# A change to a kernel

A Trainium2 kernel in raw Bass. Each change is traced through the code before it is run; then its result is given, and at the end why.

## The inputs

The reference program's inputs, by name, type and shape:

~~~text
x: float32 [8, 128, 512]
itok_B_0_7: int32 [8]
itok_B_0_2: int32 [8]
L0_cond_W: float32 [512, 512]
L0_cond_Wr: float32 [8, 512]
L0_cond_A: float32 [8, 16, 512]
L0_cond_B: float32 [8, 512, 16]
L0_attn_in_proj_w: float32 [18560, 512]
L0_attn_conv_w: float32 [10240, 1, 4]
L0_attn_conv_b: float32 [10240]
L0_attn_dt_bias: float32 [128]
L0_attn_A_log: float32 [128]
L0_attn_D: float32 [128]
L0_attn_norm_weight: float32 [8192]
L0_attn_out_proj_w: float32 [512, 8192]
L0_cond2_W: float32 [512, 512]
L0_cond2_lora_A: float32 [5, 512, 32]
L0_cond2_lora_B_w: float32 [512, 32]
L0_ffn_rmsnorm_weight: float32 [512]
L0_ffn_Wg: float32 [1376, 512]
L0_ffn_Wu: float32 [1376, 512]
L0_ffn_Wd: float32 [512, 1376]
~~~

## The kernel

This version passes the check below. Parts that the changes do not touch are left out, as marked.

~~~python
import concourse.bass as bass
from concourse import mybir
from contextlib import ExitStack
F32 = mybir.dt.float32
F32R = mybir.dt.float32r
BF16 = mybir.dt.bfloat16
I32 = mybir.dt.int32
ALU = mybir.AluOpType
ACT = mybir.ActivationFunctionType
AX = mybir.AxisListType
P = 128
NB, SEQ, DM = 8, 128, 512
TOK = NB * SEQ
HALF = TOK // 2
KT = DM // P
NH, HP = 128, 64
NG, NS = 8, 128
INTER = NH * HP
CT = INTER // P
GT = CT // NG
TAPS = 4
PAD = TAPS - 1
NCONV = 2 * NG + CT
NW = 1 + 2 * NG + 2 * CT
NE, RC = 8, 16
NL, RL = 5, 32
FF = 1376
FT = (FF + P - 1) // P
FP = FT * P
FR = FF - (FT - 1) * P
GU = 4 * (NG - 2)
DT = DM // P
CHUNKS = [(0, 512), (512, 512), (1024, FF - 1024)]
QMAX = 127.0
ROUND = 12582912.0
ROUTE_DIFF = 15
DT_SP, DT_PARTS = 9, 15
COND_LOADS = 16 * 9
NORM_STEPS, H_STEPS = 6, 4
FFN_LOADS = 16 * 11
WQ = 4
BURSTS = {0: 0, 4: 1}
DVE_TURN = (1, 2, 5, 6)
def cut(start, size):
    return slice(start, start + size) if isinstance(start, int) else bass.ds(start, size)
def need(eng, sem, count):
    if isinstance(count, int) and count <= 0:
        return
    eng.wait_ge(sem, count)
def build(nc, x_tok, x_t, lang_ids, label_ids, cond_wt, cond_rt, cond_at, cond_bt, in_w, conv_w, conv_b,
          dt_bias, a_log, d_col, norm_col, out_wt, cond2_wt, lora_at, lora_bt, rms_w, w_gate_up, w_down, out):
    ctx = ExitStack()
    with ctx:
        place = [(nc.sbuf_base + 63) // 64 * 64]
        def room(nbytes):
            at = place[0]
            place[0] += (nbytes + 31) // 32 * 32
            assert place[0] <= nc.sbuf_usable_end, place[0]
            return at
        def sb(name, shape, dt, at=None):
            size = 2 if dt == BF16 else 4
            for n in shape[1:]:
                size *= n
            return nc.alloc_sbuf_tensor_at(name, shape, dt, offset=room(size) if at is None else at)
        def sem(name):
            return ctx.enter_context(nc.semaphore(name))
# ... lines 67 to 87 left out
        G = sb("G", [P, NG, NB, SEQ], F32)
# ... lines 89 to 111 left out
        X = sb("X", [P, NB, P], F32)
        at_lm = room(8 * TOK)
        LM = sb("LM", [P, 2, TOK], F32, at_lm)
# ... lines 115 to 121 left out
        xT = sb("xT", [P, KT, TOK], F32, at_xg)
# ... lines 123 to 125 left out
        crt = sb("crt", [P, KT, NE], F32, at_xg + 4 * KT * (TOK + DM + P) + 4 * DM)
# ... lines 127 to 138 left out
        au, ex, lg, u = (sb(n, [P, TOK], F32, at_xg + 4 * TOK * i) for i, n in enumerate(["au", "ex", "lg", "u"]))
        one_e, back, inv, zero = (sb(n, [P, TOK], F32, at_xg + 4 * TOK * (4 + i))
                                  for i, n in enumerate(["one_e", "back", "inv", "zero"]))
        sp = sb("sp", [P, TOK], F32, at_lm)
        xa = sb("xa", [P, TOK], F32, at_lm + 4 * TOK)
        parts = sb("parts", [P, 3, TOK], BF16, at_wo)
        hpar = sb("hpar", [P, 4], F32, at_s + 4 * NB * 14)
# ... lines 146 to 151 left out
        def fb(name, shape, dt):
            size = 2 if dt == BF16 else 4
            for n in shape[1:]:
                size *= n
            at_f[0] += size
            return sb(name, shape, dt, at_f[0] - size)
# ... lines 158 to 184 left out
        gu_dram = nc.dram_tensor("gu_dram", [P, GU, KT, P], BF16).ap()
        wd_dram = nc.dram_tensor("wd_dram", [P, FT, DM], BF16).ap()
        ws_dram = nc.dram_tensor("ws_dram", [GU + DT, P], F32).ap()
        seg_rows = nc.dram_tensor("seg_rows", [3, NH, TOK], BF16).ap()
        psA = ctx.enter_context(nc.psum_tensor("psA", [P, TOK], F32))
        psB = ctx.enter_context(nc.psum_tensor("psB", [P, TOK], F32))
        psC = ctx.enter_context(nc.psum_tensor("psC", [P, TOK], F32))
        psX = ctx.enter_context(nc.psum_tensor("psX", [P, HALF], F32))
        psO = ctx.enter_context(nc.psum_tensor("psO", [P, HALF], F32))
        conv_ps = [psA, psB]
        tail_ps = [psX[:]] + [ps[:, half * HALF:(half + 1) * HALF] for ps in (psA, psB, psC) for half in range(2)]
        cond_loaded, par_loaded, acc_loaded = sem("cond_loaded"), sem("par_loaded"), sem("acc_loaded")
        w_loaded = [sem("w_loaded0"), sem("w_loaded1")]
        wo_loaded = [sem("wo_loaded0"), sem("wo_loaded1")]
        rows_loaded, rows_kept, seg_stored = sem("rows_loaded"), sem("rows_kept"), sem("seg_stored")
        consts = sem("consts")
        dve_consts = sem("dve_consts")
        logits_done, route = sem("logits_done"), sem("route")
        route_exp, gexp_done = sem("route_exp"), sem("gexp_done")
        low_done, gt_done, gt_copied, hg_done = sem("low_done"), sem("gt_done"), sem("gt_copied"), sem("hg_done")
        h_done, h_hi_done, h_lo_done = sem("h_done"), sem("h_hi_done"), sem("h_lo_done")
        dt_done, dt_act, dt_dve, dtT_done, dts_done = (sem("dt_done"), sem("dt_act"), sem("dt_dve"), sem("dtT_done"),
                                                       sem("dts_done"))
        w_hi_done, w_lo_done = sem("w_hi_done"), sem("w_lo_done")
# ... lines 209 to 235 left out
        def _(sp_):
            def load_w(w, slot):
                need(sp_, w_lo_done, w - 1)
                sp_.dma_start(w_raw[slot][:], in_w[cut(w, 1)].rearrange("a p k c -> (a p) k c")).then_inc(w_loaded[slot], 16)
            def load_wo(v, slot):
                need(sp_, wo_lo_done, v - 1)
                sp_.dma_start(wo_raw[slot][:], out_wt[cut(v * P, P)]).then_inc(wo_loaded[slot], 16)
            def load_rows(g):
                need(sp_, rows_kept, g)
                for r in range(3):
                    sp_.dma_start(rows_next[2 * GT * r:2 * GT * (r + 1), :], seg_rows[r, cut(2 * GT * g, 2 * GT), :]
                                  ).then_inc(rows_loaded, 16)
            for k in range(KT):
                sp_.dma_start(xT[:, k, :], x_t[k * P:(k + 1) * P, :]).then_inc(cond_loaded, 16)
            sp_.dma_start(crt[:], cond_rt.rearrange("(k p) e -> p k e", p=P)).then_inc(cond_loaded, 16)
            sp_.dma_start(idi[:], lang_ids.rearrange("(a n) -> a n", a=1).to_broadcast([P, NB])).then_inc(cond_loaded, 16)
            sp_.dma_start(cat_[:], cond_at.rearrange("(k p) e -> p k e", p=P)).then_inc(cond_loaded, 16)
            sp_.dma_start(cwt[:], cond_wt.rearrange("(k p) e -> p k e", p=P)).then_inc(cond_loaded, 16)
            sp_.dma_start(cbt[:], cond_bt).then_inc(cond_loaded, 16)
            sp_.dma_start(lab_i[:], label_ids.rearrange("(a n) -> a n", a=1).to_broadcast([P, NB])).then_inc(par_loaded, 16)
            load_w(0, 0)
            load_w(1, 1)
            sp_.dma_start(hpar[:, 0:1], dt_bias.rearrange("(h a) -> h a", a=1)).then_inc(par_loaded, 16)
            sp_.dma_start(hpar[:, 1:2], a_log.rearrange("(h a) -> h a", a=1)).then_inc(par_loaded, 16)
            sp_.dma_start(cw[:], conv_w).then_inc(par_loaded, 16)
            sp_.dma_start(cb[:], conv_b).then_inc(par_loaded, 16)
            sp_.dma_start(dcol[:], d_col).then_inc(par_loaded, 16)
            sp_.dma_start(ncol[:], norm_col).then_inc(par_loaded, 16)
            sp_.dma_start(acc[:], x_tok.rearrange("b s d -> s b d")).then_inc(acc_loaded, 16)
            for w in range(2, 6):
                load_w(w, w % 2)
            def wd_tile(m):
                sp_.dma_start(wd_raw[:], w_down[cut(m * P, P)]).then_inc(wd_loaded, 16)
            def wd_store(m):
                need(sp_, wdt_done, 2 * m + 2)
                sp_.dma_start(wd_dram[:, :, cut(m * P, P)], wd_t[:]).then_inc(turned_stored, 16)
            sp_.wait_ge(dt_dve, DT_PARTS)
            wd_tile(0)
            for r in range(3):
                sp_.dma_start(seg_rows[r], parts[:, r, :]).then_inc(seg_stored, 16)
            for w in range(6, 9):
                load_w(w, w % 2)
            for m in range(DT):
                if m + 1 < DT:
                    need(sp_, wd_rounded, 2 * m + 2)
                    wd_tile(m + 1)
                load_w(2 * m + 9, 1)
                load_w(2 * m + 10, 0)
                wd_store(m)
            for w in range(2 * DT + 9, 22):
                load_w(w, w % 2)
            sp_.wait_ge(seg_stored, 48)
            load_rows(0)
            def group(g, first, last):
                for c in range(GT):
                    n = GT * g + c
                    if not last and c == GT - 1:
                        if not first:
                            need(sp_, gu_rounded, 2 * 4 * g)
# ... lines 295 to 324 left out
            sp_.wait_ge(gate_ready, CT)
            sp_.wait_ge(turned_stored, 16 * (DT + GU))
            sp_.wait_ge(ws_stored, 16)
            sp_.dma_start(c2wt[:], cond2_wt.rearrange("(k p) e -> p k e", p=P)).then_inc(ffn_loaded, 16)
# ... lines 329 to 345 left out
        def _(pool):
# ... lines 347 to 358 left out
            def low_part(w, slot):
                need(pool, w_hi_done, w + 1)
                nc.gpsimd.tensor_tensor(w_lo[slot][:], w_raw[slot][:], w_hi[slot][:].bitcast(F32),
                                        ALU.subtract).then_inc(w_lo_done, 1)
            for w in range(4):
                low_part(w, w % 2)
# ... lines 365 to 367 left out
            def group(g, first, last):
                for c in range(GT + (1 if last else 0)):
                    n = GT * g + c
                    if not (first and c == 0):
# ... lines 372 to 376 left out
                        else:
                            need(pool, sq_steps, base + 2 * tile - 1)
                            nc.gpsimd.tensor_tensor(sq[:], xg[:, tile, :], xg[:, tile, :], ALU.mult).then_inc(sq_steps, 1)
                            need(pool, sq_steps, base + 2 * tile)
                            nc.gpsimd.tensor_tensor(sqsum[:], sqsum[:], sq[:], ALU.add).then_inc(sq_steps, 1)
                    if not first and c == 0 or c == GT:
                        gp = g if c == 0 else g + 1
# ... lines 384 to 394 left out
            def root(t):
                need(pool, norm_steps, NORM_STEPS * t + 1)
                nc.gpsimd.tensor_tensor(fst[:, 2:3], fst[:, 1:2], r_col[:, NB:NB + 1], ALU.pow).then_inc(rmsf_done, 1)
# ... lines 398 to 400 left out
        def _(act):
            def split_w(slot, pair):
                need(act, w_loaded[slot], 16 * pair + 16)
                nc.scalar.activation(w_hi[slot][:], w_raw[slot][:], ACT.Copy).then_inc(w_hi_done, 1)
            def conv_in(q, i, ps, used):
                need(act, conv_ready, q + 1)
                need(act, conv_taps, PAD * (q + 1 - used))
                nc.scalar.activation(pre[i][:, :, PAD:PAD + SEQ], ps[:].rearrange("p (b l) -> p b l", b=NB),
                                     ACT.Copy).then_inc(conv_evac, 1)
                need(act, conv_done, q + 1 - used)
                nc.scalar.activation(cv[i][:], ps[:], ACT.Identity, bias=cb[:, cut(q, 1)],
                                     scale=cw[:, cut(q, 1), PAD]).then_inc(conv_evac, 1)
# ... lines 413 to 422 left out
            act.wait_ge(par_loaded, 16 * 7)
            nc.scalar.activation(hpar[:, 2:3], hpar[:, 1:2], ACT.Exp).then_inc(dt_act, 1)
            act.wait_ge(dt_done, 1)
            nc.scalar.activation(au[:], psA[:], ACT.Abs, bias=hpar[:, 0:1]).then_inc(dt_act, 1)
            act.wait_ge(dt_act, 2)
            nc.scalar.activation(ex[:], au[:], ACT.Exp, scale=-1.0).then_inc(dt_act, 1)
            act.wait_ge(dt_act, 3)
            act.wait_ge(dve_consts, 2)
            nc.scalar.activation(lg[:], ex[:], ACT.Ln, bias=ones[:, 0:1]).then_inc(dt_act, 1)
            split_w(0, 1)
            def rounding(x, q, inv_, steps, first, rounded, at, part):
                if part == 0:
                    need(act, steps, first)
                    nc.scalar.activation(x, x, ACT.Copy, scale=inv_, bias=ROUND).then_inc(rounded, 1)
                else:
                    need(act, rounded, at + 1)
                    nc.scalar.activation(q, x, ACT.Copy, bias=-ROUND).then_inc(rounded, 1)
            def wd_round(m, part):
                if part and (not isinstance(m, int) or m):
                    need(act, wdt_ready, 2 * m)
                rounding(wd_raw[:], wd_q[:], wstat[:, 1:2], wd_steps, WQ * (m + 1), wd_rounded, 2 * m, part)
            def bc_group(g, m=None):
                for i in range(2):
                    q = 2 * g + i
                    conv_in(q, i, conv_ps[i], 2)
                    split_w((i + 1) % 2, g + 1 + i)
                    if m is not None:
                        wd_round(m, i)
                    act.wait_ge(conv_taps, PAD * (q + 1))
                    need(act, g_ready, g)
                    nc.scalar.activation(hs[i][:], cv[i][:], ACT.Silu).then_inc(conv_done, 1)
            for g in range(2):
                bc_group(g)
            bc_group(2, 0)
            with act.Fori(3, DT + 2) as g:
                bc_group(g, g - 2)
            with act.Fori(DT + 2, NG) as g:
                bc_group(g)
            conv_in(2 * NG, 0, psA, 2)
            split_w(1, 9)
            act.wait_ge(conv_taps, PAD * (2 * NG + 1))
            act.wait_ge(g_ready, NG)
            nc.scalar.activation(hs[0][:], cv[0][:], ACT.Silu).then_inc(conv_done, 1)
            def keep_rows(g):
                need(act, rows_loaded, 48 * (g + 1))
                need(act, seg_ready, 4 * GT * g)
                nc.scalar.activation(rows[:], rows_next[:], ACT.Copy).then_inc(rows_kept, 1)
            def out_high(v, slot, i, to=wo_hi):
                need(act, wo_loaded[slot], 8 * (v - slot) + 16)
                if to is wo_hi:
                    need(act, o_ready, 2 * (v - i))
                nc.scalar.activation(to[:, i, :], wo_raw[slot][:], ACT.Identity,
                                     scale=ncol[:, cut(v, 1)]).then_inc(wo_hi_done, 1)
            def gu_round(i, part):
                rounding(gu_raw[:], gu_q[:], wstat[:, 1:2], gu_steps, WQ * (i + 1), gu_rounded, 2 * i, part)
            def xg_high(gp, half, t, close=False):
                need(act, xg_done, GT * gp + 4 + 4 * half)
                u_ = 2 * NB * gp + NB * half + t
                if t >= 2 or close:
                    need(act, o_ready, u_ - 1)
                nc.scalar.activation(xh[t % 2][:], xg[:, 4 * half:4 * half + 4, t * P:(t + 1) * P],
                                     ACT.Copy).then_inc(xh_done, 1)
# ... lines 485 to 538 left out
            def copy_x(t):
                nc.scalar.activation(x1s[:], acc[:, cut(t, 1), :].rearrange("p a d -> p (a d)"), ACT.Copy).then_inc(x1s_done, 1)
            def x_turned(t):
                need(act, x1t_ready, t + 1)
                if not isinstance(t, int) or t:
                    need(act, x2_ready, t)
                nc.scalar.activation(x1t[:].rearrange("p k c -> p (k c)"), psX[:], ACT.Copy).then_inc(x1t_done, 1)
            def low_turned(t):
                need(act, lowt_ready, t + 1)
                nc.scalar.activation(lowt[:], psO[0:RL, 256:256 + P], ACT.Copy, scale=0.5).then_inc(lowt_done, 1)
            def mean_squared(t):
                need(act, x2_ready, t + 1)
                nc.scalar.activation(sqx[:], psC[:, 0:DM], ACT.Square, accum_out=fst[:, 0:1]).then_inc(ssqf_done, 1)
            def norm_round(t):
                for part in range(2):
                    rounding(x3[:], q1[:], fst[:, 4:5], norm_steps, NORM_STEPS * (t + 1), norm_rounded, 2 * t, part)
# ... lines 555 to 586 left out
        def _(dve):
            V = nc.vector
# ... lines 589 to 592 left out
            dve.wait_ge(consts, 7)
            V.tensor_tensor(pick[:], ident[0:48, 0:16], ident[0:48, 16:32], ALU.add).then_inc(dve_consts, 1)
            for b in range(HALF // SEQ):
                last = V.tensor_tensor(keep_gt[:, b * SEQ:(b + 1) * SEQ], keep_ge[:], ident[:], ALU.subtract)
            last.then_inc(dve_consts, 1)
            dve.wait_ge(dve_consts, 4)
            V.tensor_tensor(pick[:], pick[:], ident[0:48, 32:48], ALU.add).then_inc(dve_consts, 1)
            V.tensor_copy(ident_b[:], ident[:]).then_inc(dve_consts, 1)
            count = [0]
            def step(ins):
                count[0] += 1
                ins.then_inc(route, 1)
                dve.wait_ge(route, count[0])
            S, T = small, stat
            wide = lambda a: a.unsqueeze(2).to_broadcast([P, NB, NE])
            over = lambda a: a.unsqueeze(1).to_broadcast([P, NB, NE])
            dve.wait_ge(cond_loaded, COND_LOADS)
            step(V.tensor_copy(T["id"][:], idi[:]))
            step(V.tensor_tensor(S["eq"][:], wide(T["id"][:]), over(ramp[:]), ALU.is_equal))
            dve.wait_ge(logits_done, 1)
            step(V.scalar_tensor_tensor(S["logit"][:], S["eq"][:], 5.0,
                                        psX[:, 0:NB * NE].rearrange("p (b e) -> p b e", b=NB), ALU.mult, ALU.add))
            def best(src, mx, key, one):
                step(V.tensor_reduce(T[mx][:], src[:], AX.X, ALU.max))
                step(V.tensor_tensor(S["eq"][:], src[:], wide(T[mx][:]), ALU.is_equal))
                step(V.tensor_tensor(S["key"][:], S["eq"][:], over(down[:]), ALU.mult))
                step(V.tensor_reduce(T[key][:], S["key"][:], AX.X, ALU.max))
                step(V.tensor_tensor(S[one][:], S["key"][:], wide(T[key][:]), ALU.is_equal))
# ... lines 621 to 642 left out
            for o, ps in enumerate((psB, psC, psA, psB)):
                dve.wait_ge(h_hi_done, o + 1)
                V.tensor_tensor(h_lo[:, o, :], ps[:], h_hi[:, o, :].bitcast(F32), ALU.subtract).then_inc(h_lo_done, 1)
            def scales(x, stats, scale, steps, first, kept=None, after=False):
                big, inv_ = stats
                todo = [lambda: V.tensor_reduce(big, x, AX.X, ALU.max, apply_absolute_value=True),
                        lambda: V.tensor_scalar(scale, big, 1.0 / QMAX, 1e-8, ALU.mult, ALU.max)]
                if kept is not None:
                    todo += [lambda: V.tensor_copy(kept, scale)]
                todo += [lambda: V.reciprocal(inv_, scale)]
                for i, make in enumerate(todo):
                    if i or after:
                        need(dve, steps, first + i)
                    make().then_inc(steps, 1)
            def clipped(to, ps):
                return V.tensor_scalar(to, ps[:].bitcast(BF16)[:, 0:to.shape[-1]], QMAX, -QMAX, ALU.min, ALU.max)
            dt_count = [0]
            def dt_step(ins):
                dt_count[0] += 1
                ins.then_inc(dt_dve, 1)
                dve.wait_ge(dt_dve, dt_count[0])
            dve.wait_ge(par_loaded, 16 * 7)
            dve.wait_ge(dt_act, 2)
            dt_step(V.tensor_scalar(u[:], psA[:], hpar[:, 0:1], 0.0, ALU.add, ALU.max))
            dve.wait_ge(dt_act, 3)
            dt_step(V.tensor_scalar(one_e[:], ex[:], 1.0, None, ALU.add))
            dt_step(V.tensor_scalar(back[:], one_e[:], -1.0, 1e-30, ALU.add, ALU.max))
            dt_step(V.reciprocal(inv[:], back[:]))
            dt_step(V.tensor_tensor(inv[:], inv[:], ex[:], ALU.mult))
            dt_step(V.scalar_tensor_tensor(zero[:], one_e[:], 1.0, ex[:], ALU.is_equal, ALU.mult))
            dve.wait_ge(dt_act, 4)
            dt_step(V.tensor_tensor(inv[:], inv[:], lg[:], ALU.mult))
            dt_step(V.tensor_tensor(zero[:], zero[:], u[:], ALU.add))
            dt_step(V.tensor_tensor(sp[:], zero[:], inv[:], ALU.add))
            assert dt_count[0] == DT_SP
            dt_step(V.tensor_scalar(hpar[:, 3:4], hpar[:, 2:3], -1.0, None, ALU.mult))
            dt_step(V.tensor_scalar(xa[:], sp[:], hpar[:, 3:4], None, ALU.mult))
            dt_step(V.tensor_copy(parts[:, 0, :], xa[:]))
            dt_step(V.tensor_tensor(xa[:], xa[:], parts[:, 0, :], ALU.subtract))
            dt_step(V.tensor_copy(parts[:, 1, :], xa[:]))
            dt_step(V.tensor_tensor(parts[:, 2, :], xa[:], parts[:, 1, :], ALU.subtract))
            assert dt_count[0] == DT_PARTS
            def tap(q, i, k):
                need(dve, conv_evac, 2 * q + 2)
                if k < PAD - 1:
                    need(dve, conv_taps, PAD * q + PAD - 1 - k)
                out_ = cv[i][:].rearrange("p (b l) -> p b l", b=NB)
                V.scalar_tensor_tensor(out_, pre[i][:, :, k:k + SEQ], cw[:, cut(q, 1), k], out_, ALU.mult,
                                       ALU.add).then_inc(conv_taps, 1)
            def mask_g(g):
                need(dve, g_ready, g + 1)
                V.tensor_tensor(G[:, cut(g, 1), :, :].rearrange("p a b l -> p (a b) l"),
                                psC[:].rearrange("p (b l) -> p b l", b=NB),
                                keep_ge[:].unsqueeze(1).to_broadcast([P, NB, SEQ]), ALU.mult).then_inc(g_done, 1)
            for i in range(2):
                for k in (2, 1, 0):
                    tap(i, i, k)
            def bc_group(g):
                for i in range(2):
                    for k in (2, 1, 0):
                        tap(2 * g + i, i, k)
                mask_g(g - 1)
            def wd_scales(m):
                dve.wait_ge(wd_loaded, 16 * (m + 1))
                need(dve, wd_rounded, 2 * m)
                scales(wd_raw[:], (wstat[:, 0:1], wstat[:, 1:2]), wstat[:, 2:3], wd_steps, WQ * m,
                         ws[:, cut(GU + m, 1)])
            def wd_turned(m):
                for i, (ps, a, b) in enumerate(((psX, 0, 8), (psO, 8, FT))):
                    need(dve, wdt_ready, 2 * m + i + 1)
                    if i == 0:
                        need(dve, turned_stored, 16 * m)
                    clipped(wd_t[:, a:b, :].rearrange("p b c -> p (b c)"), ps).then_inc(wdt_done, 1)
            bc_group(1)
            wd_scales(0)
            bc_group(2)
            wd_turned(0)
            wd_scales(1)
            with dve.Fori(3, DT + 1) as g:
                bc_group(g)
                wd_turned(g - 2)
                wd_scales(g - 1)
            step(V.tensor_copy(lab_f[:], lab_i[:]))
            for lab in range(NL):
                last = V.tensor_scalar(label_sel[:, :, lab], lab_f[:], float(lab), None, ALU.is_equal)
            last.then_inc(dve_consts, 1)
            bc_group(DT + 1)
            wd_turned(DT - 1)
            with dve.Fori(DT + 2, NG) as g:
                bc_group(g)
            for half, ps in enumerate((psX, psO)):
                dve.wait_ge(dtT_done, half + 1)
                V.tensor_copy(dts[:, 4 * half:4 * half + 4, :], ps[:].rearrange("p (b h) -> p b h", b=4)).then_inc(dts_done, 1)
            for k in (2, 1, 0):
                tap(2 * NG, 0, k)
            mask_g(NG - 1)
            dve.wait_ge(acc_loaded, 16)
            def finish(m, tile):
                need(dve, y_ready, m + 1)
                V.scalar_tensor_tensor(hs[tile % 2][:], hs[tile % 2][:], dcol[:, cut(m, 1)], psC[:], ALU.mult,
                                       ALU.add).then_inc(y_done, 1)
                need(dve, y_done, m + 1)
                need(dve, gate_done, m + 1)
                V.tensor_tensor(xg[:, tile, :], hs[tile % 2][:], gate[:], ALU.mult).then_inc(xg_done, 1)
            def scan(n, k):
                need(dve, seg_ready, 4 * n + k + 1)
                need(dve, y_ready, n)
                V.tensor_tensor_scan(LM[:, k // 2, (k % 2) * HALF:(k % 2 + 1) * HALF], psX[:], keep_gt[:], 0.0,
                                     ALU.add, ALU.mult).then_inc(scan_done, 1)
            def xg_low(gp, half, t):
                u_ = 2 * NB * gp + NB * half + t
                need(dve, xh_done, u_ + 1)
                V.tensor_tensor(xl[t % 2][:], xg[:, 4 * half:4 * half + 4, t * P:(t + 1) * P],
                                xh[t % 2][:].bitcast(F32), ALU.subtract).then_inc(xl_done, 1)
            def add_out(gp, half, t, ps):
                u_ = 2 * NB * gp + NB * half + t
                need(dve, rms_done, gp + 1)
                need(dve, o_ready, u_ + 1)
                V.scalar_tensor_tensor(acc[:, t, :], ps, r_col[:, 2 * NB + t:2 * NB + t + 1], acc[:, t, :],
                                       ALU.mult, ALU.add).then_inc(acc_done, 1)
            def out_low(v, i, high=wo_hi, low=wo_lo):
                need(dve, wo_hi_done, v + 1)
                V.scalar_tensor_tensor(low[:, i, :], wo_raw[i % 2][:], ncol[:, cut(v, 1)], high[:, i, :].bitcast(F32),
                                       ALU.mult, ALU.subtract).then_inc(wo_lo_done, 1)
            def variance(gp):
                need(dve, ssq_ready, gp + 1)
                V.tensor_scalar(r_col[:, 0:NB], psO[:, 0:NB], 1.0 / (GT * P), 1e-5, ALU.mult, ALU.add).then_inc(var_done, 1)
            def drain_burst(gp, half):
                for t in range(NB):
                    add_out(gp, half, t, (psX, psO)[t % 2][:])
                    if t + 2 < NB:
                        xg_low(gp, half, t + 2)
# ... lines 775 to 846 left out
            def low_part(t):
                need(dve, lowf_ready, t + 1)
                V.tensor_tensor(lowm[:], psO[:, 0:NL * RL].rearrange("p (a r) -> p a r", a=NL),
                                label_sel[:, cut(t, 1), :].rearrange("p a l -> p (a l)").unsqueeze(2).to_broadcast([P, NL, RL]),
                                ALU.mult).then_inc(low_steps, 1)
                dve.wait_ge(low_steps, 2 * t + 1)
                V.tensor_reduce(low[:], lowm[:].rearrange("p a r -> p r a"), AX.X, ALU.add).then_inc(low_steps, 1)
            def mean_square(t):
                need(dve, ssqf_done, t + 1)
                V.tensor_scalar(fst[:, 1:2], fst[:, 0:1], 1.0 / DM, 1e-6, ALU.mult, ALU.add).then_inc(norm_steps, 1)
            def normed(t):
                need(dve, rmsf_done, t + 1)
                V.scalar_tensor_tensor(x3[:], psC[:, 0:DM], fst[:, 2:3], rms_s[:], ALU.mult, ALU.mult).then_inc(norm_steps, 1)
                scales(x3[:], (fst[:, 3:4], fst[:, 4:5]), fst[:, 5:6], norm_steps, NORM_STEPS * t + 2,
                       xscale[:, cut(t, 1)], after=True)
            def norm_turned(t):
                need(dve, q1t_ready, t + 1)
                clipped(q1t[:].rearrange("p k c -> p (k c)"), psX).then_inc(q1t_done, 1)
            def h_turned(t):
                for i, (ps, a, b) in enumerate(((psX, 0, 8), (psO, 8, FT))):
                    need(dve, q2t_ready, 2 * t + i + 1)
                    clipped(q2t[:, a:b, :].rearrange("p b c -> p (b c)"), ps).then_inc(q2t_done, 1)
            def finish_tile(t):
                need(dve, down_ready, t + 1)
                V.scalar_tensor_tensor(of[:], psC[:, DM:2 * DM], hscale[:, cut(t, 1)], wd_s[:], ALU.mult, ALU.mult
                                       ).then_inc(out_steps, 1)
                need(dve, out_steps, 2 * t + 1)
                tile = acc[:, cut(t, 1), :].rearrange("p a d -> p (a d)")
                V.tensor_tensor(tile, tile, of[:], ALU.add).then_inc(out_steps, 1)
            def ffn(t):
                fixed = isinstance(t, int)
# ... lines 878 to 916 left out
            finish_tile(NB - 1)
        @block.tensor
        def _(pe):
            M = nc.tensor.matmul
            def half_of(ps, half):
                return ps[:, half * HALF:(half + 1) * HALF]
            pe.wait_ge(cond_loaded, COND_LOADS)
            for t in range(NB):
                for k in range(KT):
                    last = M(psX[:, t * NE:(t + 1) * NE], xT[:, k, t * P:(t + 1) * P], crt[:, k, :],
                             start=k == 0, stop=k == KT - 1)
            last.then_inc(logits_done, 1)
            for half in range(2):
                for k in range(KT):
                    last = M(half_of(psA, half), cat_[:, k, :], half_of(xT[:, k, :], half), start=k == 0, stop=k == KT - 1)
            last.then_inc(low_done, 1)
            def base(o, ps):
                for half in range(2):
                    for k in range(KT):
                        M(half_of(ps, half), cwt[:, k, o * P:(o + 1) * P], half_of(xT[:, k, :], half), start=k == 0, stop=False)
            def lora(o, ps):
                for half in range(2):
                    pe.wait_ge(hg_done, half + 1)
                    last = M(half_of(ps, half), cbt[:, o * P:(o + 1) * P], half_of(Hg, half), start=False, stop=True)
                last.then_inc(h_done, 1)
# ... lines 942 to 958 left out
            pe.wait_ge(h_lo_done, KT)
            def project(w, slot, ps, ready, between=None):
                need(pe, w_lo_done, w + 1)
                for half in range(2):
                    for k in range(KT):
                        M(half_of(ps, half), w_hi[slot][:, k, :], half_of(h_hi[:, k, :], half), start=k == 0, stop=False)
                        M(half_of(ps, half), w_hi[slot][:, k, :], half_of(h_lo[:, k, :], half), start=False, stop=False)
                        last = M(half_of(ps, half), w_lo[slot][:, k, :], half_of(h_hi[:, k, :], half), start=False,
                                 stop=k == KT - 1)
                    if half == 0 and between:
                        between()
                last.then_inc(ready, 1)
            project(0, 0, psA, dt_done)
            pe.wait_ge(dt_act, 2)
            pe.wait_ge(dt_dve, 1)
            def gram(g):
                need(pe, conv_done, 2 * g + 2)
                need(pe, g_done, g)
                for b in range(NB):
                    last = M(psC[:, b * SEQ:(b + 1) * SEQ], hs[0][:, b * SEQ:(b + 1) * SEQ], hs[1][:, b * SEQ:(b + 1) * SEQ],
                             start=True, stop=True)
                last.then_inc(g_ready, 1)
            for i in range(2):
                project(1 + i, (1 + i) % 2, conv_ps[i], conv_ready)
            def bc_group(g):
                for i in range(2):
                    need(pe, conv_evac, 4 * g + 2 * i - 2)
                    project(2 * g + 1 + i, (1 + i) % 2, conv_ps[i], conv_ready)
                gram(g - 1)
            def turn_wd(m):
                need(pe, wd_rounded, 2 * m + 2)
                need(pe, wdt_done, 2 * m)
                for i, (ps, a, b) in enumerate(((psX, 0, 8), (psO, 8, FT))):
                    for k in range(a, b):
                        last = nc.tensor.transpose(ps[:].bitcast(BF16)[:, (k - a) * P:(k - a + 1) * P],
                                                   wd_q[:, k * P:(k + 1) * P], ident_b[:])
                    last.then_inc(wdt_ready, 1)
            bc_group(1)
            bc_group(2)
            pe.wait_ge(dve_consts, 6)
            turn_wd(0)
            with pe.Fori(3, DT + 2) as g:
                bc_group(g)
                turn_wd(g - 2)
            with pe.Fori(DT + 2, NG) as g:
                bc_group(g)
            pe.wait_ge(dt_dve, DT_SP)
            pe.wait_ge(wdt_done, 2 * DT)
            for b in range(NB):
                ps = (psX, psO)[b // 4]
                last = nc.tensor.transpose(ps[:, (b % 4) * P:(b % 4 + 1) * P], sp[:, b * SEQ:(b + 1) * SEQ], ident[:])
                if b % 4 == 3:
                    last.then_inc(dtT_done, 1)
            pe.wait_ge(conv_evac, 4 * NG - 2)
            project(17, 1, psA, conv_ready)
            gram(NG - 1)
            pe.wait_ge(dts_done, 2)
            pe.wait_ge(dve_consts, 5)
            pe.wait_ge(g_done, NG)
            def spread(g, c, k):
                if k == 0 and c == 0:
                    need(pe, rows_kept, g + 1)
                need(pe, scan_done, 4 * (GT * g + c) + k)
                M(psX[:], pick[:, 2 * c + k // 2:2 * c + k // 2 + 1].to_broadcast([6 * GT, P]),
                  half_of(rows, k % 2), start=True, stop=True).then_inc(seg_ready, 1)
# ... lines 1024 to 1059 left out
            def sum_squares(gp):
                need(pe, sq_steps, (2 * GT - 1) * (gp + 1))
                for t in range(NB):
                    last = M(psO[:, t:t + 1], sqsum[:, t * P:(t + 1) * P], ones[:, 0:1], start=True, stop=True)
                last.then_inc(ssq_ready, 1)
# ... lines 1065 to 1117 left out
            def turn_x(t):
                need(pe, x1s_done, t + 1)
                if not isinstance(t, int) or t >= 2:
                    need(pe, q1t_done, t - 1)
                for k in range(KT):
                    last = nc.tensor.transpose(psX[:, k * P:(k + 1) * P], x1s[:, k * P:(k + 1) * P], ident[:])
                last.then_inc(x1t_ready, 1)
            def adapt_base(t):
                need(pe, x1t_done, t + 1)
                if not isinstance(t, int) or t:
                    need(pe, norm_steps, NORM_STEPS * (t - 1) + 2)
                for k in range(KT):
                    M(psC[:, 0:DM], x1t[:, k, :], c2wt[:, k, :], start=k == 0, stop=False)
                if not isinstance(t, int) or t >= 3:
                    need(pe, q2t_done, 2 * (t - 2))
                for k in range(KT):
                    last = M(psO[:, 0:NL * RL], x1t[:, k, :], lat[:, k, :], start=k == 0, stop=k == KT - 1)
                last.then_inc(lowf_ready, 1)
            def adapt_low(t):
                need(pe, low_steps, 2 * t + 2)
                nc.tensor.transpose(psO[0:RL, 256:256 + P], low[:], ident[:]).then_inc(lowt_ready, 1)
                need(pe, lowt_done, t + 1)
                M(psC[:, 0:DM], lowt[:], lbt[:], start=False, stop=True).then_inc(x2_ready, 1)
            def turn_norm(t):
                need(pe, norm_rounded, 2 * t + 2)
                for k in range(KT):
                    last = nc.tensor.transpose(psX[:].bitcast(BF16)[:, k * P:(k + 1) * P], q1[:, k * P:(k + 1) * P], ident_b[:])
                last.then_inc(q1t_ready, 1)
            def gate_up(t):
                need(pe, q1t_done, t + 1)
                for i, (a, m) in enumerate(CHUNKS):
                    lo = (i % 2) * HALF
                    for j, (ps, col) in enumerate(((psA, a), (psB, FF + a))):
                        if i == 2 or i == 0 and (not isinstance(t, int) or t):
                            need(pe, chunk_scaled, 6 * t + (j - 1 if i == 0 else 1 + j))
                        for k in range(KT):
                            last = M(ps[:, lo:lo + m], q1t[:, k, :], guT[:, k, col:col + m], start=k == 0, stop=k == KT - 1)
                        last.then_inc(gu_ready, 1)
            def turn_h(t):
                need(pe, h_rounded, 2 * t + 2)
                for i, (ps, a, b) in enumerate(((psX, 0, 8), (psO, 8, FT))):
                    for k in range(a, b):
                        last = nc.tensor.transpose(ps[:].bitcast(BF16)[:, (k - a) * P:(k - a + 1) * P],
                                                   q2[:, k * P:(k + 1) * P], ident_b[:])
                    last.then_inc(q2t_ready, 1)
            def down_product(t):
                need(pe, q2t_done, 2 * t + 2)
                for k in range(FT):
                    rows_ = P if k < FT - 1 else FR
                    last = M(psC[:, DM:2 * DM], q2t[0:rows_, k, :], wdT[0:rows_, k, :], start=k == 0, stop=k == FT - 1)
                last.then_inc(down_ready, 1)
# ... lines 1169 to 1202 left out
def kernel(**inputs):
# ... lines 1204 to 1241 left out
    aps = {k: nc.dram_tensor(k, v.shape, mybir.dt.from_np(v.dtype), kind="ExternalInput").ap()
           for k, v in arrays.items()}
    out = nc.dram_tensor("out", (NB, SEQ, DM), F32, kind="ExternalOutput").ap()
# ... lines 1245 to 1248 left out
~~~

## The check

Each version is built for the chip and then run in the instruction-level simulator with its race detector on. The run must end, and the outputs must be finite and agree with the reference within bounds. A version can fail by a data race, a semaphore race, a deadlock, NaN or inf, wrong values, a read of memory that it has not written, or a refusal by the build. The simulator fills memory that was never written with NaN and refuses most reads of bytes that still belong to an earlier tile. The race detector takes semaphore waits and drains, with what follows from them, as order. Queue order serves between TensorE's matmuls and transposes, except in the row-tile case below; on another engine it does not order a compute instruction's write after an earlier compute instruction's read, whatever the distance. It also counts as data races, when nothing orders them, two engines on one PSUM bank and 32-partition quadrant, reads included; two matmuls from different row tiles of one tiling mode into one bank and quadrant; and two Pool instructions in which different Q7 cores both read or both write the same 16 partitions, the cores being counted from each operand's start partition. A wait on an engine's compute instruction covers its earlier compute instructions. Most reads of SBUF or PSUM bytes last written under another tensor's name are refused, padding included.

## Change 1, to the kernel above

~~~diff
--- before.py
+++ after.py
@@ -35,7 +35,7 @@
 ROUND = 12582912.0
 ROUTE_DIFF = 15
 DT_SP, DT_PARTS = 9, 15
-COND_LOADS = 16 * 9
+COND_LOADS = 16 * 4
 NORM_STEPS, H_STEPS = 6, 4
 FFN_LOADS = 16 * 11
 WQ = 4
@@ -193,6 +193,7 @@
         psO = ctx.enter_context(nc.psum_tensor("psO", [P, HALF], F32))
         conv_ps = [psA, psB]
         tail_ps = [psX[:]] + [ps[:, half * HALF:(half + 1) * HALF] for ps in (psA, psB, psC) for half in range(2)]
+        crt_loaded, x_loaded = sem("crt_loaded"), [sem(f"x_loaded{k}") for k in range(KT)]
         cond_loaded, par_loaded, acc_loaded = sem("cond_loaded"), sem("par_loaded"), sem("acc_loaded")
         w_loaded = [sem("w_loaded0"), sem("w_loaded1")]
         wo_loaded = [sem("wo_loaded0"), sem("wo_loaded1")]
@@ -245,9 +246,9 @@
                 for r in range(3):
                     sp_.dma_start(rows_next[2 * GT * r:2 * GT * (r + 1), :], seg_rows[r, cut(2 * GT * g, 2 * GT), :]
                                   ).then_inc(rows_loaded, 16)
+            sp_.dma_start(crt[:], cond_rt.rearrange("(k p) e -> p k e", p=P)).then_inc(crt_loaded, 16)
             for k in range(KT):
-                sp_.dma_start(xT[:, k, :], x_t[k * P:(k + 1) * P, :]).then_inc(cond_loaded, 16)
-            sp_.dma_start(crt[:], cond_rt.rearrange("(k p) e -> p k e", p=P)).then_inc(cond_loaded, 16)
+                sp_.dma_start(xT[:, k, :], x_t[k * P:(k + 1) * P, :]).then_inc(x_loaded[k], 16)
             sp_.dma_start(idi[:], lang_ids.rearrange("(a n) -> a n", a=1).to_broadcast([P, NB])).then_inc(cond_loaded, 16)
             sp_.dma_start(cat_[:], cond_at.rearrange("(k p) e -> p k e", p=P)).then_inc(cond_loaded, 16)
             sp_.dma_start(cwt[:], cond_wt.rearrange("(k p) e -> p k e", p=P)).then_inc(cond_loaded, 16)
@@ -262,7 +263,7 @@
             sp_.dma_start(dcol[:], d_col).then_inc(par_loaded, 16)
             sp_.dma_start(ncol[:], norm_col).then_inc(par_loaded, 16)
             sp_.dma_start(acc[:], x_tok.rearrange("b s d -> s b d")).then_inc(acc_loaded, 16)
-            for w in range(2, 6):
+            for w in range(2, 8):
                 load_w(w, w % 2)
             def wd_tile(m):
                 sp_.dma_start(wd_raw[:], w_down[cut(m * P, P)]).then_inc(wd_loaded, 16)
@@ -273,16 +274,16 @@
             wd_tile(0)
             for r in range(3):
                 sp_.dma_start(seg_rows[r], parts[:, r, :]).then_inc(seg_stored, 16)
-            for w in range(6, 9):
+            for w in range(8, 11):
                 load_w(w, w % 2)
             for m in range(DT):
                 if m + 1 < DT:
                     need(sp_, wd_rounded, 2 * m + 2)
                     wd_tile(m + 1)
-                load_w(2 * m + 9, 1)
-                load_w(2 * m + 10, 0)
+                load_w(2 * m + 11, 1)
+                load_w(2 * m + 12, 0)
                 wd_store(m)
-            for w in range(2 * DT + 9, 22):
+            for w in range(2 * DT + 11, 22):
                 load_w(w, w % 2)
             sp_.wait_ge(seg_stored, 48)
             load_rows(0)
@@ -446,18 +447,18 @@
                     q = 2 * g + i
                     conv_in(q, i, conv_ps[i], 2)
                     split_w((i + 1) % 2, g + 1 + i)
-                    if m is not None:
-                        wd_round(m, i)
+                    if m is not None and i == 0:
+                        wd_round(m, 0)
+                        wd_round(m, 1)
                     act.wait_ge(conv_taps, PAD * (q + 1))
                     need(act, g_ready, g)
                     nc.scalar.activation(hs[i][:], cv[i][:], ACT.Silu).then_inc(conv_done, 1)
-            for g in range(2):
+            for g in range(3):
                 bc_group(g)
-            bc_group(2, 0)
-            with act.Fori(3, DT + 2) as g:
-                bc_group(g, g - 2)
-            with act.Fori(DT + 2, NG) as g:
-                bc_group(g)
+            bc_group(3, 0)
+            with act.Fori(4, DT + 3) as g:
+                bc_group(g, g - 3)
+            bc_group(DT + 3)
             conv_in(2 * NG, 0, psA, 2)
             split_w(1, 9)
             act.wait_ge(conv_taps, PAD * (2 * NG + 1))
@@ -656,32 +657,33 @@
                     make().then_inc(steps, 1)
             def clipped(to, ps):
                 return V.tensor_scalar(to, ps[:].bitcast(BF16)[:, 0:to.shape[-1]], QMAX, -QMAX, ALU.min, ALU.max)
-            dt_count = [0]
-            def dt_step(ins):
-                dt_count[0] += 1
-                ins.then_inc(dt_dve, 1)
-                dve.wait_ge(dt_dve, dt_count[0])
+            dt_chain = [
+                lambda: V.tensor_scalar(u[:], psA[:], hpar[:, 0:1], 0.0, ALU.add, ALU.max),
+                lambda: V.tensor_scalar(one_e[:], ex[:], 1.0, None, ALU.add),
+                lambda: V.tensor_scalar(back[:], one_e[:], -1.0, 1e-30, ALU.add, ALU.max),
+                lambda: V.reciprocal(inv[:], back[:]),
+                lambda: V.tensor_tensor(inv[:], inv[:], ex[:], ALU.mult),
+                lambda: V.scalar_tensor_tensor(zero[:], one_e[:], 1.0, ex[:], ALU.is_equal, ALU.mult),
+                lambda: V.tensor_tensor(inv[:], inv[:], lg[:], ALU.mult),
+                lambda: V.tensor_tensor(zero[:], zero[:], u[:], ALU.add),
+                lambda: V.tensor_tensor(sp[:], zero[:], inv[:], ALU.add),
+                lambda: V.tensor_scalar(hpar[:, 3:4], hpar[:, 2:3], -1.0, None, ALU.mult),
+                lambda: V.tensor_scalar(xa[:], sp[:], hpar[:, 3:4], None, ALU.mult),
+                lambda: V.tensor_copy(parts[:, 0, :], xa[:]),
+                lambda: V.tensor_tensor(xa[:], xa[:], parts[:, 0, :], ALU.subtract),
+                lambda: V.tensor_copy(parts[:, 1, :], xa[:]),
+                lambda: V.tensor_tensor(parts[:, 2, :], xa[:], parts[:, 1, :], ALU.subtract)]
+            assert len(dt_chain) == DT_PARTS
+            def dt_steps(a, b):
+                for i in range(a, b):
+                    if i:
+                        dve.wait_ge(dt_dve, i)
+                    dt_chain[i]().then_inc(dt_dve, 1)
             dve.wait_ge(par_loaded, 16 * 7)
             dve.wait_ge(dt_act, 2)
-            dt_step(V.tensor_scalar(u[:], psA[:], hpar[:, 0:1], 0.0, ALU.add, ALU.max))
-            dve.wait_ge(dt_act, 3)
-            dt_step(V.tensor_scalar(one_e[:], ex[:], 1.0, None, ALU.add))
-            dt_step(V.tensor_scalar(back[:], one_e[:], -1.0, 1e-30, ALU.add, ALU.max))
-            dt_step(V.reciprocal(inv[:], back[:]))
-            dt_step(V.tensor_tensor(inv[:], inv[:], ex[:], ALU.mult))
-            dt_step(V.scalar_tensor_tensor(zero[:], one_e[:], 1.0, ex[:], ALU.is_equal, ALU.mult))
+            dt_steps(0, 1)
             dve.wait_ge(dt_act, 4)
-            dt_step(V.tensor_tensor(inv[:], inv[:], lg[:], ALU.mult))
-            dt_step(V.tensor_tensor(zero[:], zero[:], u[:], ALU.add))
-            dt_step(V.tensor_tensor(sp[:], zero[:], inv[:], ALU.add))
-            assert dt_count[0] == DT_SP
-            dt_step(V.tensor_scalar(hpar[:, 3:4], hpar[:, 2:3], -1.0, None, ALU.mult))
-            dt_step(V.tensor_scalar(xa[:], sp[:], hpar[:, 3:4], None, ALU.mult))
-            dt_step(V.tensor_copy(parts[:, 0, :], xa[:]))
-            dt_step(V.tensor_tensor(xa[:], xa[:], parts[:, 0, :], ALU.subtract))
-            dt_step(V.tensor_copy(parts[:, 1, :], xa[:]))
-            dt_step(V.tensor_tensor(parts[:, 2, :], xa[:], parts[:, 1, :], ALU.subtract))
-            assert dt_count[0] == DT_PARTS
+            dt_steps(1, 4)
             def tap(q, i, k):
                 need(dve, conv_evac, 2 * q + 2)
                 if k < PAD - 1:
@@ -697,10 +699,13 @@
             for i in range(2):
                 for k in (2, 1, 0):
                     tap(i, i, k)
+                dt_steps(4 + 3 * i, 7 + 3 * i)
             def bc_group(g):
                 for i in range(2):
                     for k in (2, 1, 0):
                         tap(2 * g + i, i, k)
+                    if isinstance(g, int) and g == 1:
+                        dt_steps(10 + 3 * i, 13 + 3 * i if i == 0 else DT_PARTS)
                 mask_g(g - 1)
             def wd_scales(m):
                 dve.wait_ge(wd_loaded, 16 * (m + 1))
@@ -714,22 +719,22 @@
                         need(dve, turned_stored, 16 * m)
                     clipped(wd_t[:, a:b, :].rearrange("p b c -> p (b c)"), ps).then_inc(wdt_done, 1)
             bc_group(1)
+            bc_group(2)
             wd_scales(0)
-            bc_group(2)
+            bc_group(3)
             wd_turned(0)
             wd_scales(1)
-            with dve.Fori(3, DT + 1) as g:
+            with dve.Fori(4, DT + 2) as g:
                 bc_group(g)
-                wd_turned(g - 2)
-                wd_scales(g - 1)
+                wd_turned(g - 3)
+                wd_scales(g - 2)
             step(V.tensor_copy(lab_f[:], lab_i[:]))
             for lab in range(NL):
                 last = V.tensor_scalar(label_sel[:, :, lab], lab_f[:], float(lab), None, ALU.is_equal)
             last.then_inc(dve_consts, 1)
-            bc_group(DT + 1)
+            bc_group(DT + 2)
             wd_turned(DT - 1)
-            with dve.Fori(DT + 2, NG) as g:
-                bc_group(g)
+            bc_group(DT + 3)
             for half, ps in enumerate((psX, psO)):
                 dve.wait_ge(dtT_done, half + 1)
                 V.tensor_copy(dts[:, 4 * half:4 * half + 4, :], ps[:].rearrange("p (b h) -> p b h", b=4)).then_inc(dts_done, 1)
@@ -920,12 +925,14 @@
             M = nc.tensor.matmul
             def half_of(ps, half):
                 return ps[:, half * HALF:(half + 1) * HALF]
+            pe.wait_ge(crt_loaded, 16)
+            for k in range(KT):
+                pe.wait_ge(x_loaded[k], 16)
+                for t in range(NB):
+                    last = M(psX[:, t * NE:(t + 1) * NE], xT[:, k, t * P:(t + 1) * P], crt[:, k, :],
+                             start=k == 0 and t == 0, stop=k == KT - 1 and t == NB - 1)
+            last.then_inc(logits_done, 1)
             pe.wait_ge(cond_loaded, COND_LOADS)
-            for t in range(NB):
-                for k in range(KT):
-                    last = M(psX[:, t * NE:(t + 1) * NE], xT[:, k, t * P:(t + 1) * P], crt[:, k, :],
-                             start=k == 0, stop=k == KT - 1)
-            last.then_inc(logits_done, 1)
             for half in range(2):
                 for k in range(KT):
                     last = M(half_of(psA, half), cat_[:, k, :], half_of(xT[:, k, :], half), start=k == 0, stop=k == KT - 1)
@@ -993,15 +1000,15 @@
                         last = nc.tensor.transpose(ps[:].bitcast(BF16)[:, (k - a) * P:(k - a + 1) * P],
                                                    wd_q[:, k * P:(k + 1) * P], ident_b[:])
                     last.then_inc(wdt_ready, 1)
-            bc_group(1)
-            bc_group(2)
+            with pe.Fori(1, 3) as g:
+                bc_group(g)
+            bc_group(3)
             pe.wait_ge(dve_consts, 6)
             turn_wd(0)
-            with pe.Fori(3, DT + 2) as g:
+            with pe.Fori(4, DT + 3) as g:
                 bc_group(g)
-                turn_wd(g - 2)
-            with pe.Fori(DT + 2, NG) as g:
-                bc_group(g)
+                turn_wd(g - 3)
+            bc_group(DT + 3)
             pe.wait_ge(dt_dve, DT_SP)
             pe.wait_ge(wdt_done, 2 * DT)
             for b in range(NB):
~~~

### Trace

1. Hunks in order.
 - `COND_LOADS` goes from 144 to 64. New semaphores are `crt_loaded` and four `x_loaded`.
 - SP loads `crt` first, then four `xT` slices, each on its own semaphore.
 - SP moves two more weight loads before the `dt_dve` wait, and the later load indices shift by 2.
 - ACT runs both parts of `wd_round` at i == 0 and starts them one group later.
 - DVE's dt chain becomes `dt_chain`, with pieces run between taps. The `wd_*` calls move one group later.
 - PE builds the logits k-outer in `psX`, with a single start. Its group loops are regrouped.

2. Does 64 match the loads left on `cond_loaded`? They are `idi`, `cat_`, `cwt` and `cbt`, which is 4×16 = 64. DVE waits for this before `idi`, PE before `cat_`. `crt` and each `xT[:, k, :]` are awaited by PE at a full 16, one DMA per semaphore, so no increment from another transfer can fill a count.

3. Do the logits accumulate correctly? Output t covers fp32 columns 8t..8t+7 of `psX`, 64 columns in one bank, with 128 output partitions and so all four quadrants. The start at k=0, t=0 clears the whole bank's bits and writes columns 0..7. At k=0, t=1 there is no start and the bits of columns 8..15 are clear, so the write overwrites; the same holds up to t=7. For k=1..3 the bits are set and the writes add. The Trainium skill's PSUM page gives this as a valid idiom for disjoint columns whose first start is the only one in the bank, and says the last flag has no effect. `logits_done` sits on the last matmul, and matmuls complete in order. Values match.

4. Is later reuse of the `xT` region still ordered after its loads? ACT writes `au` over it after `dt_done`. PE posts that after passing all the load waits and finishing its reads. Closed.

5. Which w does each ACT split take? `split_w((i+1)%2, g+1+i)` takes w = 2g+3 and 2g+4. g=0 gives 3,4; g=3 gives 9,10; g=7 gives 17,18; then 19. SP order is now 0..7, the `dt_dve` 15 wait, 8,9,10, then 11+2m and 12+2m (11..18), then 19,20,21. No index is lost or doubled. 11+2m is odd in slot 1, and 12+2m is even in slot 0.

6. Can SP's wait for `dt_dve` 15 starve anyone? `load_w(7)` needs `w_lo_done` 6, which needs w=5 split in ACT group 1, i=0; it is loaded. Step 14 of the chain follows DVE's taps of q=3, needing `conv_evac` 8. ACT's `conv_in(3)` needs `conv_ready` 4, which PE makes from w=4, loaded early. The i=0 `Silu` before it needs `g_ready` 1. PE's `gram(0)` comes after projecting w=4 and needs `conv_done` 2. Nothing there needs w=8 or `wd_raw`. Closed.

7. Trip m=0 of the down-weight path. DVE `wd_scales(0)` follows `bc_group(2)`, whose `mask_g(1)` needs `g_ready` 2. ACT group 3, i=0 splits w=9, which SP loaded before its `wd_rounded` wait, then needs `wd_steps` 4. It gives `wd_rounded` 1 and 2. SP loads tile 1, then 11 (`w_lo_done` 10, w=9) and 12 (11, w=10, split at i=1). PE finishes `bc_group(3)`, then `turn_wd(0)`. DVE's `wd_turned(0)` gives `wdt_done` 2, and SP stores.

8. Middle trip, m=1. ACT g=4 splits 11, then needs `wd_steps` 8. DVE reaches `wd_scales(1)` right after `wd_turned(0)`, before its `bc_group(4)`, and tile 1 is loaded. Part 1 needs `wdt_ready` 2 because m is no int, so `wd_q` is not overwritten under PE. DVE's `wd_turned(1)` needs `turned_stored` 16. SP reaches that store after load 12, whose condition ACT met in group 3. Ordered both ways.

9. Last trip, m=3. ACT g=6 and PE g=6 are the loops' last values. DVE loop values 4 and 5 run `wd_turned(1)`, `wd_turned(2)` and `wd_scales(2)`, `wd_scales(3)`; then come `bc_group(6)`, `wd_turned(3)` and `bc_group(7)`. SP's 17 needs `w_lo_done` 16 and 18 needs 17, from w=15 and 16, split in g=6. ACT group 7 takes 17 and 18. Load 19 follows `wd_store(3)`, which needs `wdt_done` 8 and not w=19. PE's dt transposes into `psX` and `psO` wait for `wdt_done` 8. Every engine covers groups 0..7.

10. Could ACT now rounding both parts at i=0 break `wd_raw`? Part 1 waits `rounded` at 2m+1, so the in-place result is complete. SP reloads after 2m+2, and DVE rewrites `wstat` only after `wd_rounded` 2m. Closed.

11. Is the chain split complete? Pieces are 0; 1–3; 4–6; 7–9; 10–12; 13–14. Each step i waits `dt_dve` ≥ i, only DVE increments it, and `dt_act` 4 covers `ex`, `lg` and `hpar[:, 2:3]`. PE's early wait of 1 guards `psA` before projection 2 of q=0, and ACT's `Abs` is covered by `dt_act` 2.

12. The wait for the last step on DVE itself is gone. Which later DVE writes touch what steps 13 and 14 read? `LM` is over `xa`: `scan` needs `seg_ready`, then `rows_kept`, then rows loaded by SP, which passed `dt_dve` 15. `wo_lo` needs `wo_hi_done`, from a load SP issues after the same wait. `wstat` follows `wd_loaded`, also after it. Ordered by semaphores.

13. The chain's scratch now lives during the first convolutions. Does anything write it early? ACT already wrote `pre[0]`, `cv[0]` and, up to w=3, `w_hi` without waiting for the chain. Among the newly early writers is the `Silu` into `hs[0]`, `hs[1]` once `conv_taps` reaches 3 and 6. `hs` is used together with `xg` in `finish`, and `LM` and the output weights are in use in the same groups, so it should be apart from `at_xg`, `at_lm` and `at_wo`. `hpar` lies at `at_s + 4 * NB * 14`, whose placement is left out. If that lay inside `hs`, step 9 or 10 would race; the printed lines show no such overlap. `gram(0)` writes only `psC`. `mask_g(0)` writes only `G`.

14. PE's `Fori(1, 3)`: at g=1 `need` with an expression emits `wait_ge(g_done, 0)`, met at once; at g=2 it is 1. `conv_evac` counts are 2, 4, 6, 8. Slots depend only on i. `dve_consts` 6 does not rely on the later label increment, and DVE made it before.

15. Forecast: no fault follows from the printed lines. The riskiest new access is `hs` written while the dt chain still reads its scratch. For `xa` and `parts`, reuse is closed by `sp_.wait_ge(dt_dve, DT_PARTS)`; for `hpar` only the unseen layout could spoil it. A pass is expected, with a data race as the likeliest alternative.

Verdict before the run: it passes the check (chance of passing: 82 in 100).

### Result

The version passed the check.

## Why change 1 passed

A near version deadlocked:

~~~text
DeadlockException: Deadlock detected!
simulate(): machine quiescent with 54 timeline(s) still parked — deadlock:
  core 0 I-1109: parked on SemWait { wait: SyncWait { sync_type: semaphore, id: 118, ant_name: Some("route"), wait_mode: sem_ge_imm, wait_value: Some(15), wait_reg: None }, receive_overhead_ns: 8 }
  core 0 I-201: parked on SemWait { wait: SyncWait { sync_type: semaphore, id: 134, ant_name: Some("w_lo_done"), wait_mode: sem_ge_imm, wait_value: Some(3), wait_reg: None }, receive_overhead_ns: 0 }
[cut]
~~~

From that version to this one:

~~~diff
--- before.py
+++ after.py
@@ -36,5 +36,5 @@
 ROUTE_DIFF = 15
 DT_SP, DT_PARTS = 9, 15
-COND_LOADS = 16 * 9
+COND_LOADS = 16 * 4
 NORM_STEPS, H_STEPS = 6, 4
 FFN_LOADS = 16 * 11
~~~

The easiest place to break was the count on `cond_loaded`. The change moves `crt` to `crt_loaded` and the four `xT` slices to `x_loaded[k]`. Only `idi`, `cat_`, `cwt` and `cbt` still increment `cond_loaded`, 4 × 16 = 64. `COND_LOADS = 16 * 4` matches that.

The near version differs in that line alone and keeps 144, which five fewer loads can never reach. PE then stops at `pe.wait_ge(cond_loaded, COND_LOADS)` after the logits, and DVE stops at its own before any `route` step, so a wait for `route` 15 stays parked. Without PE there is no `dt_done`. ACT never reaches `split_w(0, 1)`, so `w_lo_done` stops at 2 and SP's `load_w(4, 0)` parks on 3. Both printed waits are downstream. The root waits are not among the printed lines, but the one-line difference fixes the cause. The rule is from the code: a `wait_ge` needs increments that sum to its value.

The k-outer logits also hold. One start clears the bank's bits, and disjoint columns then overwrite at k=0 and add later, an idiom the Trainium skill's PSUM page allows.

The trace in hindsight. The forecast was right. Step 2 decided it: it recounted four loads as 64 and checked both the DVE and the PE wait, exactly where the near version hangs. Step 3 closed the single-start accumulation.

Steps 5 to 9 recount correctly: splits 2g+3 and 2g+4, `load_w(7)` needing 6, store 3 needing `wdt_done` 8.

Step 13 rested on left-out placements of `hs` and `hpar`, and step 12 partly on that of `wo_lo`. The pass settles, for the simulator's race detector, the doubt about `hpar` lying inside `hs`; a chip run was not run.

To carry over. When loads move from a shared semaphore to their own, recount the increments left on the shared one and compare the sum with every wait on it, on each engine.
